# A change to a kernel

A Trainium2 kernel in raw Bass. Each change is traced through the code before it is run; then its result is given, and at the end why.

## The inputs

The reference program's inputs, by name, type and shape:

~~~text
x: float32 [3125, 128]
src: int32 [50000]
dst: int32 [50000]
edge_type_16: int32 [50000]
L0_gnn_eps: float32 [1]
L0_gnn_W1: float32 [128, 128]
L0_gnn_b1: float32 [128]
L0_gnn_W2: float32 [128, 128]
L0_gnn_b2: float32 [128]
L1_gnn_bases: float32 [8, 128, 128]
L1_gnn_coefficients: float32 [16, 8]
L1_gnn_w_self: float32 [128, 128]
~~~

## The kernel

This version passes the check below.

~~~python
import numpy as np
import concourse.bass as bass
from concourse import mybir
from contextlib import ExitStack
F32 = mybir.dt.float32
F16 = mybir.dt.float16
BF16 = mybir.dt.bfloat16
I32 = mybir.dt.int32
ALU = mybir.AluOpType
ACT = mybir.ActivationFunctionType
AX = mybir.AxisListType
N_NODES, N_EDGES, D, N_REL, N_BASES = 3125, 50000, 128, 16, 8
P = 128
TILES = 25
NP = N_NODES // TILES
DIV_MUL, DIV_SHIFT = 5243, 17
BUCKETS = -(-TILES // 2)
WIDE = 2 * NP
EC = 400
EP = N_EDGES // EC
SORTS = [(0, 0, 144, 13, 3), (0, 144, 256, 11, 4), (1, 0, 400, 5, 9)]
COLS = [cols for _, _, cols, _, _ in SORTS]
GROUP = [group for *_, group, _ in SORTS]
GROUPS = [groups for *_, groups in SORTS]
RING = [a * b for a, b in zip(GROUP, GROUPS)]
MOST = [(EP * cols + BUCKETS * (P - 1)) // P for cols in COLS]
ROUNDS = [-(-most // ring) for most, ring in zip(MOST, RING)]
CHUNKS = [rounds * ring for rounds, ring in zip(ROUNDS, RING)]
CHUNKS_BEFORE = [sum(CHUNKS[:s]) for s in range(3)]
COLS_BEFORE = [sum(COLS[:s]) for s in range(3)]
WIDEST = max(CHUNKS)
HOTS = [13, 22, 9]
assert all(ring % hots == 0 for ring, hots in zip(RING, HOTS))
GROW = [-(-group // 4) * 4 for group in GROUP]
BATCH = 8
BATCH_BUFS = 2
BESIDE_ROUNDS = [0, 3, 6]
ALONE_ROUND = [0, 0, 3]
PER_ROUND = [0] + [COLS[s] // (BATCH * BESIDE_ROUNDS[s]) // BATCH_BUFS * BATCH_BUFS for s in (1, 2)]
ALONE = [COLS[s] // BATCH - BESIDE_ROUNDS[s] * PER_ROUND[s] for s in range(3)]
BATCHES_BEFORE = [c // BATCH for c in COLS_BEFORE]
assert all(n % BATCH_BUFS == 0 for n in PER_ROUND) and all(c % BATCH == 0 for c in COLS)
BIG = 1000.0
PARTS_OF = 3
BANK = 512
BT = BANK // D
NBANK = -(-TILES // BT)
SPLIT = 112
EPS = 1e-5
ACT_FIRST = 5
BASES_FIRST = 4
Z_LAG = 4
def build(nc, x, src, dst, etype, eps, W1, b1, W2, b2, bases, coef, w_self, out):
    ctx = ExitStack()
    with ctx:
        def sb(name, shape, dt):
            return ctx.enter_context(nc.sbuf_tensor(name, shape, dt))
        def sem(name):
            return ctx.enter_context(nc.semaphore(name))
        h_table = nc.dram_tensor("h_table", [N_NODES, PARTS_OF * D], BF16).ap()
        z_table = nc.dram_tensor("z_table", [N_NODES * N_REL, D], F32).ap()
        iota_i = sb("iota_i", [P, BANK], I32)
        pidx_i = sb("pidx_i", [P, 4], I32)
        iota_f = sb("iota_f", [P, BANK], F32)
        iota_h = sb("iota_h", [P, BANK], F16)
        iota_run = sb("iota_run", [P, P, BATCH], F16)
        pidx = sb("pidx", [P, 4], F32)
        ident = sb("ident", [P, P], F32)
        before = sb("before", [P, P], F32)
        ones = sb("ones", [P, P], F32)
        zeros_h = sb("zeros_h", [P, P], F16)
        w1_sb = sb("w1_sb", [D, D], F32)
        w2_sb = sb("w2_sb", [D, D], F32)
        ws_sb = sb("ws_sb", [D, D], F32)
        wsT = sb("wsT", [D, D], F32)
        b1_sb = sb("b1_sb", [D, 1], F32)
        b2_sb = sb("b2_sb", [NP, 1, D], F32)
        eps1 = sb("eps1", [P, 1], F32)
        ident_eps = sb("ident_eps", [P, P], F32)
        coef_sb = sb("coef_sb", [P, N_REL * N_BASES], F32)
        bases_sb = sb("bases_sb", [D, N_BASES, D], F32)
        w_rel = sb("w_rel", [D, N_REL, D], F32)
        ends_i = [sb("dst_i", [EP, EC], I32), sb("src_i", [EP, EC], I32)]
        dst_i, src_i = ends_i
        type_i = sb("type_i", [EP, EC], I32)
        t0 = sb("t0", [EP, EC], I32)
        t1 = sb("t1", [EP, EC], I32)
        low_i = sb("low_i", [EP, EC], I32)
        bucket_h = sb("bucket_h", [EP, EC], F16)
        row_i = sb("row_i", [EP, EC], I32)
        scratch = sb("scratch", [P, BUCKETS * EC // 2], F32)
        member_flat = scratch[0:EP, :].bitcast(BF16)
        s0, s1, s2 = (scratch[:, i * WIDEST:(i + 1) * WIDEST].bitcast(I32) for i in range(3))
        pad_f = scratch[:, 3 * WIDEST:4 * WIDEST]
        spare = sb("spare", [P, 8240], F32)
        pos_i = sb("pos_i", [EP, EC], I32)
        chunk_f = [sb(f"chunk_f{l}", [EP, EC], F32) for l in range(2)]
        place_h = [sb(f"place_h{l}", [EP, EC], F16) for l in range(2)]
        code_a = [sb(f"code_a{l}", [EP, EC], F16) for l in range(2)]
        code_b = [sb(f"code_b{l}", [EP, EC], F32) for l in range(2)]
        count = sb("count", [EP, BUCKETS], F32)
        lower = sb("lower", [EP, BUCKETS], F32)
        adjust = sb("adjust", [EP, BUCKETS], F32)
        need_i = sb("need_i", [P, BUCKETS], I32)
        need_f = sb("need_f", [P, BUCKETS], F32)
        upto = sb("upto", [P, BUCKETS], F32)
        le_scr = sb("le_scr", [P, BUCKETS], F32)
        tile_of = sb("tile_of", [P, 4], F32)
        tile_off = [sb(f"tile_off{s}", [1, ROUNDS[s] * GROUPS[s], GROW[s]], I32) for s in range(3)]
        chunk_hot = sb("chunk_hot", [EP, BATCH_BUFS, BATCH, WIDEST], F16)
        place_hot = sb("place_hot", [EP, BATCH_BUFS, P, BATCH], F16)
        place_val_a = sb("place_val_a", [EP, BATCH_BUFS, P, BATCH], F16)
        place_val_b = sb("place_val_b", [EP, BATCH_BUFS, BATCH, P], F16)
        row_of = [sb(f"row_of{s}", [P, CHUNKS[s]], I32) for s in range(3)]
        key_of = [sb(f"key_of{s}", [P, CHUNKS[s]], F32) for s in range(3)]
        row_stage = sb("row_stage", [P, max(GROUPS), max(GROUP)], I32)
        gathered = sb("gathered", [P, RING[1] * PARTS_OF * D // 2], F32)
        gathered_of = [gathered[:, :].bitcast(BF16).rearrange("p (k j d) -> p k j d", j=PARTS_OF, d=D)] * 2 + [
            gathered[:, 0:RING[2] * D].rearrange("p (k d) -> p k d", d=D)]
        node_hot = sb("node_hot", [P, max(HOTS[1] // 2, HOTS[2]) * WIDE], F32)
        node_hot_of = [node_hot[:, :].bitcast(BF16).rearrange("p (k n) -> p k n", n=WIDE)] * 2 + [
            node_hot[:, 0:HOTS[2] * WIDE].rearrange("p (k n) -> p k n", n=WIDE)]
        x_sb = sb("x_sb", [NP, TILES, D], F32)
        h_sb = sb("h_sb", [NP, TILES, D], F32)
        stats = sb("stats", [NP, TILES, 6], F32)
        mv = sb("mv", [NP, TILES, 2], F32)
        sd = sb("sd", [NP, TILES], F32)
        rstd = sb("rstd", [NP, TILES], F32)
        shift = sb("shift", [NP, TILES], F32)
        row_sum = sb("row_sum", [NP, TILES], F32)
        square_sum = sb("square_sum", [NP, TILES], F32)
        neg_mean = sb("neg_mean", [NP, TILES, 1], F32)
        rstd0 = sb("rstd0", [NP, TILES, 1], F32)
        epsc = sb("epsc", [P, 1], F32)
        w_part = gathered[:, 0:N_REL * D].rearrange("p (r d) -> p r d", d=D)
        h_parts = gathered[0:NP, N_REL * D:N_REL * D + TILES * PARTS_OF * D // 2].bitcast(BF16).rearrange(
            "p (t j d) -> p t j d", j=PARTS_OF, d=D)
        featT = gathered[:, N_REL * D:N_REL * D + TILES * NP]
        rest = spare[0:NP, BUCKETS * COLS[0]:BUCKETS * COLS[0] + TILES * D].rearrange("p (t d) -> p t d", d=D)
        w_part_dve = spare[:, BUCKETS * EC:BUCKETS * EC + N_REL * D].rearrange("p (r d) -> p r d", d=D)
        z_stage = spare[0:NP, 0:4 * 1024].rearrange("p (s n) -> p s n", s=4)
        h2T = spare[:, 4096:4096 + TILES * NP]
        hidT = spare[:, 7224:7724]
        y_sum = spare[0:NP, 7724:7724 + BT * D].rearrange("p (t d) -> p t d", d=D)
        ps = ctx.enter_context(nc.psum_tensor("ps", [P, 8, BANK], F32))
        psf = ps[:, :, :].rearrange("p b c -> p (b c)")
        LASTB = NBANK - 1
        USED = NP
        pre_ps = ps[0:EP, 7, 448:448 + BUCKETS]
        tot_ps = ps[:, 7, 480:480 + BUCKETS]
        room = BANK - USED
        sort_regions = []
        for w in CHUNKS:
            parts = [(0, 0, w, ps[:, 7, 0:w]), (1, 0, min(w, room), ps[:, LASTB, USED:USED + min(w, room)])]
            if w > room:
                parts.append((1, room, w, ps[:, 7, w:w + w - room]))
            sort_regions.append(parts)
        ld_edge, ld_eps, ld_type, ld_x, ld_w, ld_c = sem("ld_edge"), sem("ld_eps"), sem("ld_type"), sem("ld_x"), sem("ld_w"), sem("ld_c")
        iota_done = sem("iota_done")
        consts_done = sem("consts_done")
        v = sem("v")
        a = sem("a")
        count_ready = sem("count_ready")
        prefix_done = sem("prefix_done")
        tileof_ready = sem("tileof_ready")
        tilerow_done = sem("tilerow_done")
        toff_ready = sem("toff_ready")
        place_ready = sem("place_ready")
        batch_ready = sem("batch_ready")
        val_ready = sem("val_ready")
        batch_used = sem("batch_used")
        sorted_read = sem("sorted_read")
        decoded = sem("decoded")
        staged = [[sem(f"staged{l}_{g}") for g in range(GROUPS[l])] for l in range(3)]
        begun = sem("begun")
        got = [[sem(f"got{l}_{g}") for g in range(GROUPS[l])] for l in range(3)]
        nhot_ready = sem("nhot_ready")
        nhot_used = sem("nhot_used")
        var_ready = sem("var_ready")
        sd_ready = sem("sd_ready")
        rstd0_ready = sem("rstd0_ready")
        centred = sem("centred")
        keys_decoded = sem("keys_decoded")
        parts_ready = sem("parts_ready")
        rest_ready = sem("rest_ready")
        eps_ready = sem("eps_ready")
        norm_ready = sem("norm_ready")
        h_ready = sem("h_ready")
        h_stored = sem("h_stored")
        rst_ready = sem("rst_ready")
        featT_ps = sem("featT_ps")
        featT_ready = sem("featT_ready")
        hid_ps = sem("hid_ps")
        hid_ready = sem("hid_ready")
        y_ps = sem("y_ps")
        y_used = sem("y_used")
        h2T_ps = sem("h2T_ps")
        h2T_ready = sem("h2T_ready")
        wsT_ps = sem("wsT_ps")
        wsT_ready = sem("wsT_ready")
        wrel_ready = sem("wrel_ready")
        z_ps = sem("z_ps")
        z_even, z_odd = sem("z_even"), sem("z_odd")
        z_stored = [sem(f"z_stored{s}") for s in range(4)]
        out_ready = sem("out_ready")
        out_stored = sem("out_stored")
        x_rows = x.rearrange("(p t) d -> p t d", t=TILES)
        h_rows = h_table.rearrange("(p t) (j d) -> p t j d", t=TILES, d=D)
        z_rows = z_table.rearrange("(p t r) d -> p t (r d)", t=TILES, r=N_REL)
        out_rows = out.rearrange("(p t) d -> p t d", t=TILES)
        PARTS = ((0, SPLIT), (SPLIT, NP))
        groups = [(BT * g, min(TILES, BT * (g + 1))) for g in range(NBANK)]
        def z_half(n):
            return psf[0:NP, (4 + 2 * (n % 2)) * BANK:(6 + 2 * (n % 2)) * BANK]
        def batches_alone(engine, s, sort_batch, first, last):
            turns = (last - first) // BATCH_BUFS
            if turns:
                with engine.Fori(0, turns) as r:
                    for b in range(BATCH_BUFS):
                        sort_batch(s, r * BATCH_BUFS + (first + b), (BATCHES_BEFORE[s] + first + b) % BATCH_BUFS)
            for b in range(first + turns * BATCH_BUFS, last):
                sort_batch(s, b, (BATCHES_BEFORE[s] + b) % BATCH_BUFS)
        def rounds_beside(engine, s, group_work, sort_batch, between=None):
            mid, per_round, alone = ALONE_ROUND[s + 1], PER_ROUND[s + 1], ALONE[s + 1]
            for r0, r1, taken in ((0, mid, 0), (mid, BESIDE_ROUNDS[s + 1], alone)):
                if r0 == r1:
                    continue
                if taken:
                    batches_alone(engine, s + 1, sort_batch, mid * per_round, mid * per_round + alone)
                    if between:
                        between()
                with engine.Fori(r0, r1) as r:
                    for g in range(GROUPS[s]):
                        group_work(s, g, r)
                        for b in range(g * per_round // GROUPS[s], (g + 1) * per_round // GROUPS[s]):
                            sort_batch(s + 1, r * per_round + (taken + b), (BATCHES_BEFORE[s + 1] + taken + b) % BATCH_BUFS)
        def rounds_rest(engine, s, group_work):
            beside = (BESIDE_ROUNDS + [0])[s + 1]
            if beside < ROUNDS[s]:
                with engine.Fori(beside, ROUNDS[s]) as r:
                    for g in range(GROUPS[s]):
                        group_work(s, g, r)
        block = ctx.enter_context(nc.Block())
        def stage_rows(sp, s):
            sp.wait_ge(decoded, s + 1)
            if s:
                for g in range(GROUPS[s]):
                    sp.wait_ge(nhot_used, CHUNKS_BEFORE[s] - RING[s - 1] + min((g + 1) * GROUP[s], RING[s - 1]) + RING[0])
                    sp.dma_start(row_stage[:, g, 0:GROUP[s]],
                                 row_of[s][:, g * GROUP[s]:(g + 1) * GROUP[s]]).then_inc(staged[s][g], 16)
            with nc.sync.Fori(min(s, 1), ROUNDS[s]) as r:
                for g in range(GROUPS[s]):
                    sp.wait_ge(nhot_used, r * RING[s] + (CHUNKS_BEFORE[s] + (g + 1) * GROUP[s] + RING[0] - RING[s]))
                    sp.dma_start(row_stage[:, g, 0:GROUP[s]],
                                 row_of[s][:, bass.ds(r * RING[s] + g * GROUP[s], GROUP[s])]).then_inc(staged[s][g], 16)
        @block.sync
        def _(sp):
            for t, d in ((dst_i, dst), (src_i, src)):
                sp.dma_start(t[:, :], d.rearrange("(p c) -> p c", c=EC)).then_inc(ld_edge, 16)
            for p0, p1 in PARTS:
                sp.dma_start(x_sb[p0:p1, :, :], x_rows[p0:p1, :, :]).then_inc(ld_x, 16)
            sp.dma_start(coef_sb[:, :], coef.rearrange("(o r) b -> o (r b)", o=1).to_broadcast([P, N_REL * N_BASES])).then_inc(ld_c, 16)
            sp.dma_start(bases_sb[:, :, :], bases.rearrange("b i o -> i b o")).then_inc(ld_c, 16)
            sp.dma_start(eps1[:, :], eps.rearrange("(o d) -> o d", o=1).to_broadcast([P, 1])).then_inc(ld_eps, 16)
            sp.dma_start(type_i[:, :], etype.rearrange("(p c) -> p c", c=EC)).then_inc(ld_type, 16)
            sp.dma_start(w1_sb[:, :], W1).then_inc(ld_w, 16)
            sp.dma_start(w2_sb[:, :], W2).then_inc(ld_w, 16)
            sp.dma_start(ws_sb[:, :], w_self).then_inc(ld_w, 16)
            sp.dma_start(b1_sb[:, :], b1.rearrange("(p o) -> p o", o=1)).then_inc(ld_w, 16)
            sp.dma_start(b2_sb[:, 0, :], b2.rearrange("(o d) -> o d", o=1).to_broadcast([NP, D])).then_inc(ld_w, 16)
            sp.wait_ge(parts_ready, PARTS_OF)
            for p0, p1 in PARTS:
                sp.dma_start(h_rows[p0:p1, :, :, :], h_parts[p0:p1, :, :, :]).then_inc(h_stored, 16)
            stage_rows(sp, 0)
            stage_rows(sp, 1)
            for t in range(TILES):
                for half in range(2):
                    slot = (2 * t + half) % 4
                    if half == 0:
                        sp.wait_ge(z_even, t + 1)
                    else:
                        sp.wait_ge(z_odd, t + 1)
                    for p0, p1 in PARTS:
                        sp.dma_start(z_rows[p0:p1, t, half * 1024:(half + 1) * 1024],
                                     z_stage[p0:p1, slot, :]).then_inc(z_stored[slot], 16)
            stage_rows(sp, 2)
            for g in range(NBANK):
                sp.wait_ge(out_ready, g + 1)
                a0, a1 = groups[g]
                for p0, p1 in PARTS:
                    sp.dma_start(out_rows[p0:p1, a0:a1, :], x_sb[p0:p1, a0:a1, :]).then_inc(out_stored, 16)
            sp.wait_ge(out_stored, 32 * NBANK)
        @block.gpsimd
        def _(pool):
            pool.iota(iota_i[:, :], [[1, BANK]], base=0, channel_multiplier=0).then_inc(iota_done, 1)
            pool.iota(pidx_i[:, :], [[P, 4]], base=0, channel_multiplier=1).then_inc(iota_done, 1)
            def add_bases(b0, b1):
                for b in range(b0, b1):
                    base = bases_sb[:, b:b + 1, :].to_broadcast([D, N_REL, D])
                    share = coef_sb[:, :].rearrange("p (r b) -> p r b", b=N_BASES)[:, :, b:b + 1].to_broadcast([D, N_REL, D])
                    pool.tensor_tensor((w_part if b else w_rel)[:, :, :], base, share, ALU.mult).then_inc(wrel_ready, 1)
                    if b:
                        pool.wait_ge(wrel_ready, 2 * b)
                        pool.tensor_tensor(w_rel[:, :, :], w_rel[:, :, :], w_part[:, :, :], ALU.add).then_inc(wrel_ready, 1)
                        pool.wait_ge(wrel_ready, 2 * b + 1)
            pool.wait_ge(ld_c, 32)
            add_bases(0, 3)
            pool.wait_ge(rstd0_ready, 1)
            pool.tensor_tensor(h_sb[:, :, :], x_sb[:, :, :], neg_mean[:, :, :].to_broadcast([NP, TILES, D]),
                               ALU.add).then_inc(centred, 1)
            pool.wait_ge(centred, 1)
            pool.tensor_tensor(h_sb[:, :, :], h_sb[:, :, :], rstd0[:, :, :].to_broadcast([NP, TILES, D]),
                               ALU.mult).then_inc(centred, 1)
            pool.wait_ge(parts_ready, 1)
            pool.tensor_tensor(rest[:, :, :], h_sb[:, :, :], h_parts[:, :, 0, :], ALU.subtract).then_inc(rest_ready, 1)
            pool.wait_ge(rest_ready, 1)
            pool.tensor_copy(h_parts[:, :, 1, :], rest[:, :, :]).then_inc(parts_ready, 1)
            pool.wait_ge(parts_ready, 2)
            pool.tensor_tensor(h_parts[:, :, 2, :], rest[:, :, :], h_parts[:, :, 1, :], ALU.subtract).then_inc(parts_ready, 1)
            add_bases(3, BASES_FIRST)
            for s in range(3):
                table = h_table if s < 2 else z_table
                if s == 2:
                    for q in range(3):
                        pool.wait_ge(z_stored[q], 32 * ((2 * TILES - q + 3) // 4))
                with nc.gpsimd.Fori(0, ROUNDS[s]) as r:
                    for g in range(GROUPS[s]):
                        if s < 2:
                            pool.wait_ge(h_stored, 32)
                        else:
                            pool.wait_ge(z_stored[3], 32 * ((2 * TILES - 3 + 3) // 4))
                        pool.wait_ge(staged[s][g], r * 16 + 16)
                        pool.sem_inc(begun, 1)
                        for i in range(GROUP[s]):
                            place = gathered_of[s][:, g * GROUP[s] + i]
                            pool.indirect_dma_start(
                                place.rearrange("p j d -> p (j d)") if s < 2 else place, None, table,
                                bass.IndirectOffsetOnAxis(ap=row_stage[:, g, i:i + 1], axis=0)).then_inc(got[s][g], 16)
        @block.scalar
        def _(act):
            done = 0
            def own(ins):
                nonlocal done
                ins.then_inc(a, 1)
                done += 1
                act.wait_ge(a, done)
            act.wait_ge(consts_done, 1)
            act.wait_ge(ld_x, 32)
            for t in range(TILES):
                last = nc.scalar.activation(h_sb[:, t, :], x_sb[:, t, :], ACT.Copy, accum_out=row_sum[:, t:t + 1])
            own(last)
            own(nc.scalar.activation(neg_mean[:, :, 0], row_sum[:, :], ACT.Copy, scale=-1.0 / D))
            for t in range(TILES):
                last = nc.scalar.activation(h_sb[:, t, :], x_sb[:, t, :], ACT.Square, bias=neg_mean[:, t, :],
                                            accum_out=square_sum[:, t:t + 1])
            own(last)
            nc.scalar.activation(sd[:, :], square_sum[:, :], ACT.Sqrt, bias=epsc[0:NP, :], scale=1.0 / D).then_inc(sd_ready, 1)
            def sort_batch(s, batch, buf):
                l, c0, *_ = SORTS[s]
                act.wait_ge(place_ready, batch + (BATCHES_BEFORE[s] + 1))
                for i in range(BATCH):
                    nc.scalar.activation(place_val_b[:, buf, i, :], place_hot[:, buf, :, i], ACT.Copy,
                                         scale=code_b[l][:, bass.ds(batch * BATCH + (c0 + i), 1)]).then_inc(val_ready, 1)
            for b in range(ACT_FIRST):
                sort_batch(0, b, b % BATCH_BUFS)
            act.wait_ge(centred, 2)
            nc.scalar.activation(h_sb[:, :, :], h_sb[:, :, :], ACT.Relu).then_inc(h_ready, 1)
            act.wait_ge(h_ready, 1)
            nc.scalar.copy(h_parts[:, :, 0, :], h_sb[:, :, :]).then_inc(parts_ready, 1)
            batches_alone(nc.scalar, 0, sort_batch, ACT_FIRST, ALONE[0])
            for s in (1, 2):
                batches_alone(nc.scalar, s, sort_batch, 0, COLS[s] // BATCH)
            def z_odd_copies(tiles):
                for t in tiles:
                    n = 2 * t + 1
                    act.wait_ge(z_ps, n + 1)
                    if n >= 4:
                        act.wait_ge(z_stored[n % 4], 32 * (n // 4))
                    nc.scalar.copy(z_stage[:, n % 4, :], z_half(n)).then_inc(z_odd, 1)
            for step in range(NBANK + Z_LAG):
                z_tiles = range(*groups[step - Z_LAG]) if step >= Z_LAG else ()
                g = step
                if 0 <= g < NBANK:
                    act.wait_ge(hid_ps, g + 1)
                    w = (groups[g][1] - groups[g][0]) * NP
                    nc.scalar.activation(hidT[:, 0:w], ps[:, 2, 0:w], ACT.Relu, bias=b1_sb[:, :]).then_inc(hid_ready, 1)
                g = step - 3
                if 0 <= g < NBANK:
                    a0, a1 = groups[g]
                    act.wait_ge(h2T_ps, g + 1)
                    nc.scalar.copy(h2T[:, a0 * NP:a1 * NP], ps[:, g % 2, 0:(a1 - a0) * NP]).then_inc(h2T_ready, 1)
                z_odd_copies(z_tiles[:2])
                g = step - 2
                if 0 <= g < NBANK:
                    act.wait_ge(norm_ready, g + 1)
                    for t in range(*groups[g]):
                        last = nc.scalar.activation(h_sb[:, t, :], x_sb[:, t, :], ACT.Relu, bias=shift[:, t:t + 1],
                                                    scale=rstd[:, t:t + 1])
                    last.then_inc(h_ready, 1)
                z_odd_copies(z_tiles[2:])
                g = step - 1
                if 0 <= g < NBANK:
                    a0, a1 = groups[g]
                    act.wait_ge(var_ready, g + 1)
                    nc.scalar.activation(sd[:, a0:a1], mv[:, a0:a1, 1], ACT.Sqrt, bias=epsc[0:NP, :]).then_inc(sd_ready, 1)
        @block.vector
        def _(dve):
            done = 0
            def own(ins):
                nonlocal done
                ins.then_inc(v, 1)
                done += 1
                dve.wait_ge(v, done)
            V = nc.vector
            dve.wait_ge(iota_done, 2)
            V.tensor_copy(iota_f[:, :], iota_i[:, :])
            V.tensor_copy(iota_h[:, :], iota_i[:, :])
            V.memset(ones[:, :], 1.0)
            V.memset(zeros_h[:, :], 0.0)
            V.memset(epsc[:, :], EPS)
            for l in range(2):
                V.memset(place_h[l][:, :], 0.0)
                V.memset(code_a[l][:, :], 0.0)
            V.tensor_copy(iota_run[:, :, :],
                          iota_i[:, 0:P].rearrange("p (v o) -> p v o", o=1).to_broadcast([P, P, BATCH]))
            own(V.tensor_copy(pidx[:, :], pidx_i[:, :]))
            V.tensor_scalar(ident[:, :], iota_f[:, 0:P], pidx[:, 0:1], None, ALU.is_equal)
            V.tensor_scalar(before[:, :], iota_f[:, 0:P], pidx[:, 0:1], None, ALU.is_gt).then_inc(consts_done, 1)
            def mean_var(a0, a1):
                for t in range(a0, a1):
                    last = V.bn_stats(stats[:, t, :], x_sb[:, t, :])
                own(last)
                for t in range(a0, a1):
                    last = V.bn_aggr(mv[:, t, :], stats[:, t, :])
                last.then_inc(var_ready, 1)
            dve.wait_ge(ld_edge, 32)
            def rank_views(s):
                l, c0, cols, *_ = SORTS[s]
                cs = slice(c0, c0 + cols)
                row = (src_i if l == 0 else row_i)[:, cs]
                member_f = member_flat[:, 0:BUCKETS * cols]
                running_f = spare[0:EP, 0:BUCKETS * cols]
                return l, cs, row, low_i[:, cs], t0[:, cs], t1[:, cs], member_f, running_f
            def rank_count(s):
                l, cs, row, low, scr0, scr1, member_f, running_f = rank_views(s)
                cols = COLS[s]
                key = ends_i[l][:, cs]
                member = member_f.rearrange("p (b c) -> p b c", c=cols)
                running = running_f.rearrange("p (b c) -> p b c", c=cols)
                if l == 1:
                    dve.wait_ge(ld_type, 16)
                    own(V.scalar_tensor_tensor(row, dst_i[:, cs], float(N_REL), type_i[:, cs], ALU.mult, ALU.add))
                own(V.tensor_scalar(scr0, key, float(DIV_MUL), None, ALU.mult))
                own(V.tensor_scalar(low, scr0, DIV_SHIFT, None, ALU.logical_shift_right))
                own(V.scalar_tensor_tensor(scr0, low, -float(TILES), key, ALU.mult, ALU.add))
                V.tensor_scalar(scr1, scr0, 1, None, ALU.bitwise_and)
                own(V.tensor_scalar(scr0, scr0, 1, None, ALU.logical_shift_right))
                own(V.scalar_tensor_tensor(low, scr1, float(NP), low, ALU.mult, ALU.add))
                own(V.tensor_copy(bucket_h[:, cs], scr0))
                for b in range(BUCKETS):
                    last = V.tensor_scalar(member[:, b, :], bucket_h[:, cs], float(b), None, ALU.is_equal)
                own(last)
                own(V.tensor_tensor_scan(running_f, member_f, member_f, 0.0, ALU.add, ALU.bypass))
                V.tensor_copy(count[:, 0:1], running[:, 0, cols - 1:cols])
                V.tensor_tensor(count[:, 1:BUCKETS], running[:, 1:BUCKETS, cols - 1], running[:, 0:BUCKETS - 1, cols - 1],
                                ALU.subtract).then_inc(count_ready, 1)
                dve.wait_ge(prefix_done, s + 1)
                dve.wait_ge(count_ready, s + 1)
                V.tensor_copy(lower[:, :], pre_ps)
                own(V.tensor_scalar(need_i[:, :], tot_ps, float(P - 1), None, ALU.add))
                own(V.tensor_scalar(need_i[:, :], need_i[:, :], 7, None, ALU.logical_shift_right))
                own(V.tensor_copy(need_f[:, :], need_i[:, :]))
                own(V.tensor_tensor_scan(upto[:, :], need_f[:, :], need_f[:, :], 0.0, ALU.add, ALU.bypass))
                for q in range(4):
                    own(V.tensor_scalar(le_scr[:, :], upto[:, :], pidx[:, q:q + 1], 0.0, ALU.is_le, ALU.add,
                                        accum_out=tile_of[:, q:q + 1]))
                V.tensor_scalar(tile_of[:, :], tile_of[:, :], float(BUCKETS - 1), float(2 * D), ALU.min, ALU.mult).then_inc(tileof_ready, 1)
                own(V.tensor_tensor(need_f[:, :], upto[:, :], need_f[:, :], ALU.subtract))
                own(V.scalar_tensor_tensor(adjust[:, :], need_f[0:EP, :], float(P), lower[:, :], ALU.mult, ALU.add))
                own(V.scalar_tensor_tensor(adjust[:, :], adjust[:, :], -1.0, count[:, :], ALU.add, ALU.add))
                own(V.tensor_tensor(adjust[:, :], adjust[:, :], running[:, :, cols - 1], ALU.subtract))
                dve.wait_ge(tilerow_done, s + 1)
                V.tensor_copy(tile_off[s][:, :, 0:GROUP[s]],
                              ps[0:1, 7, 0:CHUNKS[s]].rearrange("p (g i) -> p g i", i=GROUP[s])).then_inc(toff_ready, 1)
            def rank_place(s):
                l, cs, row, low, scr0, scr1, member_f, running_f = rank_views(s)
                spot = pos_i[:, cs]
                member = member_f.rearrange("p (b c) -> p b c", c=COLS[s])
                running = running_f.rearrange("p (b c) -> p b c", c=COLS[s])
                for b in range(BUCKETS):
                    last = V.scalar_tensor_tensor(running[:, b, :], running[:, b, :], adjust[:, b:b + 1], member[:, b, :],
                                                  ALU.add, ALU.mult)
                own(last)
                own(V.tensor_reduce(chunk_f[l][:, cs], running.rearrange("p b c -> p c b"), AX.X, ALU.add))
                own(V.tensor_copy(spot, chunk_f[l][:, cs]))
                V.tensor_scalar(scr0, spot, 7, None, ALU.logical_shift_right)
                own(V.tensor_scalar(scr1, spot, P - 1, None, ALU.bitwise_and))
                V.tensor_copy(chunk_f[l][:, cs], scr0)
                own(V.tensor_copy(place_h[l][:, cs], scr1))
                V.tensor_scalar(scr0, row, 8, 4, ALU.logical_shift_right, ALU.logical_shift_left)
                own(V.tensor_scalar(scr1, low, 4, None, ALU.logical_shift_right))
                own(V.scalar_tensor_tensor(scr0, scr0, 1.0, scr1, ALU.add, ALU.add))
                own(V.tensor_scalar(scr1, scr0, 2048.0, -4096.0, ALU.is_gt, ALU.mult))
                own(V.tensor_tensor(code_a[l][:, cs], scr0, scr1, ALU.add))
                V.tensor_scalar(scr0, row, 255, 4, ALU.bitwise_and, ALU.logical_shift_left)
                own(V.tensor_scalar(scr1, low, 15, None, ALU.bitwise_and))
                own(V.scalar_tensor_tensor(code_b[l][:, cs], scr0, -2048.0, scr1, ALU.add, ALU.add))
            def sort_batch(s, batch, buf):
                l, c0, *_ = SORTS[s]
                dve.wait_ge(batch_used, batch + (BATCHES_BEFORE[s] + 1))
                run = bass.ds(batch * BATCH + c0, BATCH)
                V.tensor_tensor(place_hot[:, buf, :, :], iota_run[0:EP, :, :],
                                place_h[l][:, run].rearrange("p (o c) -> p o c", o=1).to_broadcast([EP, P, BATCH]),
                                ALU.is_equal).then_inc(place_ready, 1)
                for i in range(BATCH):
                    V.tensor_scalar(chunk_hot[:, buf, i, 0:CHUNKS[s]], iota_h[0:EP, 0:CHUNKS[s]],
                                    chunk_f[l][:, bass.ds(batch * BATCH + (c0 + i), 1)], None, ALU.is_equal)
                dve.wait_ge(place_ready, batch + (BATCHES_BEFORE[s] + 1))
                V.tensor_tensor(place_val_a[:, buf, :, :], place_hot[:, buf, :, :],
                                code_a[l][:, run].rearrange("p (o c) -> p o c", o=1).to_broadcast([EP, P, BATCH]),
                                ALU.mult).then_inc(batch_ready, 1)
            def read_sorted(s):
                dve.wait_ge(batch_used, BATCH_BUFS + BATCHES_BEFORE[s] + COLS[s] // BATCH)
                if s:
                    dve.wait_ge(nhot_used, RING[0] + CHUNKS_BEFORE[s - 1] + BESIDE_ROUNDS[s] * RING[s - 1])
                w = CHUNKS[s]
                pa = ps[:, 7, 0:w]
                V.tensor_scalar(s0[:, 0:w], pa, -1.0, None, ALU.add)
                V.tensor_scalar(s2[:, 0:w], pa, 0.0, 4096.0, ALU.is_lt, ALU.mult)
                last = V.tensor_scalar(pad_f[:, 0:w], pa, 0.0, BIG, ALU.is_equal, ALU.mult)
                for k, c0, c1, where in sort_regions[s]:
                    if k == 1:
                        last = V.tensor_scalar(s1[:, c0:c1], where, 2048.0, None, ALU.add)
                last.then_inc(sorted_read, 1)
                dve.wait_ge(sorted_read, s + 1)
                if s < 2:
                    V.memset(ps[:, LASTB, USED:BANK], 0.0)
            def decode_rows(s):
                w = CHUNKS[s]
                own(V.tensor_tensor(s0[:, 0:w], s0[:, 0:w], s2[:, 0:w], ALU.add))
                own(V.tensor_scalar(s0[:, 0:w], s0[:, 0:w], 0.0, None, ALU.max))
                own(V.tensor_scalar(s2[:, 0:w], s0[:, 0:w], 4, 8, ALU.logical_shift_right, ALU.logical_shift_left))
                own(V.tensor_scalar(row_of[s][:, :], s1[:, 0:w], 4, None, ALU.logical_shift_right))
                V.tensor_tensor(row_of[s][:, :], row_of[s][:, :], s2[:, 0:w], ALU.add).then_inc(decoded, 1)
                dve.wait_ge(decoded, s + 1)
            def decode_keys(s):
                w = CHUNKS[s]
                own(V.tensor_scalar(s0[:, 0:w], s0[:, 0:w], 15, 4, ALU.bitwise_and, ALU.logical_shift_left))
                own(V.tensor_scalar(s1[:, 0:w], s1[:, 0:w], 15, None, ALU.bitwise_and))
                own(V.tensor_tensor(pad_f[:, 0:w], pad_f[:, 0:w], s0[:, 0:w], ALU.add))
                V.tensor_tensor(key_of[s][:, :], pad_f[:, 0:w], s1[:, 0:w], ALU.add).then_inc(keys_decoded, 1)
                dve.wait_ge(keys_decoded, s + 1)
            def node_hots(s, g, r):
                for i in range(GROUP[s]):
                    k = g * GROUP[s] + i
                    dve.wait_ge(nhot_used, r * RING[s] + (CHUNKS_BEFORE[s] + k + 1 + RING[0] - HOTS[s]))
                    V.tensor_scalar(node_hot_of[s][:, k % HOTS[s], :], (iota_h if s < 2 else iota_f)[:, 0:WIDE], key_of[s][:, bass.ds(r * RING[s] + k, 1)],
                                    None, ALU.is_equal).then_inc(nhot_ready, 1)
            def add_bases():
                dve.wait_ge(wrel_ready, 2 * BASES_FIRST - 1)
                for b in range(BASES_FIRST, N_BASES):
                    base = bases_sb[:, b:b + 1, :].to_broadcast([D, N_REL, D])
                    share = coef_sb[:, :].rearrange("p (r b) -> p r b", b=N_BASES)[:, :, b:b + 1].to_broadcast([D, N_REL, D])
                    own(V.tensor_tensor(w_part_dve[:, :, :], base, share, ALU.mult))
                    V.tensor_tensor(w_rel[:, :, :], w_rel[:, :, :], w_part_dve[:, :, :], ALU.add).then_inc(wrel_ready, 2)
                    dve.wait_ge(wrel_ready, 2 * b + 1)
            rank_count(0)
            rank_place(0)
            for b in range(BATCH_BUFS):
                sort_batch(0, b, b)
            dve.wait_ge(sd_ready, 1)
            V.reciprocal(rstd0[:, :, 0], sd[:, :]).then_inc(rstd0_ready, 1)
            batches_alone(nc.vector, 0, sort_batch, BATCH_BUFS, ALONE[0])
            read_sorted(0)
            decode_rows(0)
            decode_keys(0)
            dve.wait_ge(ld_eps, 16)
            own(V.tensor_scalar(eps1[:, :], eps1[:, :], 1.0, None, ALU.add))
            V.tensor_scalar(ident_eps[:, :], ident[:, :], eps1[:, :], None, ALU.mult).then_inc(eps_ready, 1)
            dve.wait_ge(parts_ready, PARTS_OF)
            rank_count(1)
            for s in (1, 2):
                rank_place(s)
                if s > 1:
                    dve.wait_ge(nhot_used, RING[0] + CHUNKS_BEFORE[s - 1])
                rounds_beside(nc.vector, s - 1, node_hots, sort_batch, add_bases if s == 2 else None)
                if s < 2:
                    read_sorted(s)
                    decode_rows(s)
                    decode_keys(s)
                    rounds_rest(nc.vector, s - 1, node_hots)
                    rank_count(s + 1)
            dve.wait_ge(nhot_used, RING[0] + CHUNKS_BEFORE[2])
            for g, (a0, a1) in enumerate(groups):
                n = min(WIDE, (a1 - a0) * NP)
                if g == LASTB:
                    dve.wait_ge(batch_used, BATCH_BUFS + BATCHES_BEFORE[2] + COLS[2] // BATCH)
                V.tensor_copy(featT[:, a0 * NP:a1 * NP].rearrange("p (b n) -> p b n", n=n),
                              ps[:, g, 0:(a1 - a0) * D].rearrange("p (b c) -> p b c", c=min(2, a1 - a0) * D)[:, :, 0:n]
                              ).then_inc(rst_ready, 1)
            read_sorted(2)
            def z_even_copies(tiles):
                for t in tiles:
                    n = 2 * t
                    dve.wait_ge(z_ps, n + 1)
                    if n >= 4:
                        dve.wait_ge(z_stored[n % 4], 32 * (n // 4))
                    V.tensor_copy(z_stage[:, n % 4, :], z_half(n)).then_inc(z_even, 1)
            for step in range(NBANK + Z_LAG):
                z_tiles = range(*groups[step - Z_LAG]) if step >= Z_LAG else ()
                z_even_copies(z_tiles[:2])
                if step == NBANK + 2:
                    decode_rows(2)
                if step == NBANK + 3:
                    decode_keys(2)
                g = step - 2
                if 0 <= g < NBANK:
                    a0, a1 = groups[g]
                    dve.wait_ge(sd_ready, g + 2)
                    own(V.reciprocal(rstd[:, a0:a1], sd[:, a0:a1]))
                    V.scalar_tensor_tensor(shift[:, a0:a1], mv[:, a0:a1, 0], -1.0, rstd[:, a0:a1],
                                           ALU.mult, ALU.mult).then_inc(norm_ready, 1)
                g = step - 1
                if 0 <= g < NBANK:
                    a0, a1 = groups[g]
                    y = y_sum[:, 0:a1 - a0, :]
                    dve.wait_ge(y_ps, g + 1)
                    V.tensor_tensor(y, ps[0:NP, 3, 0:(a1 - a0) * D].rearrange("p (t d) -> p t d", d=D),
                                    b2_sb[:, :, :].to_broadcast([NP, a1 - a0, D]), ALU.add).then_inc(y_used, 1)
                    dve.wait_ge(y_used, g + 1)
                    own(V.scalar_tensor_tensor(x_sb[:, a0:a1, :], y, 0.0, x_sb[:, a0:a1, :], ALU.max, ALU.add))
                    mean_var(a0, a1)
                z_even_copies(z_tiles[2:])
            dve.wait_ge(wsT_ps, 1)
            V.tensor_copy(wsT[:, :], ps[:, 7, 0:D]).then_inc(wsT_ready, 1)
            rounds_rest(nc.vector, 2, node_hots)
            dve.wait_ge(nhot_used, RING[0] + sum(CHUNKS))
            for g, (a0, a1) in enumerate(groups):
                V.tensor_tensor(x_sb[:, a0:a1, :], x_sb[:, a0:a1, :],
                                psf[0:NP, a0 * D:a1 * D].rearrange("p (t d) -> p t d", d=D), ALU.add).then_inc(out_ready, 1)
        @block.tensor
        def _(pe):
            T = nc.tensor
            pe.sem_inc(nhot_used, RING[0])
            pe.sem_inc(batch_used, BATCH_BUFS)
            pe.wait_ge(consts_done, 1)
            def zero_bank(b):
                return T.matmul(ps[:, b, :], zeros_h[:, :], iota_h[:, :], start=True, stop=False, skip_group_check=True)
            def rank_sums(l):
                pe.wait_ge(count_ready, l + 1)
                T.matmul(pre_ps, before[0:EP, 0:EP], count[:, :], start=True, stop=True)
                T.matmul(tot_ps, ones[0:EP, :], count[:, :], start=True, stop=True).then_inc(prefix_done, 1)
                pe.wait_ge(tileof_ready, l + 1)
                for q in range(-(-CHUNKS[l] // P)):
                    w = min(P, CHUNKS[l] - q * P)
                    last = T.matmul(ps[0:1, 7, q * P:q * P + w], tile_of[:, q:q + 1], ident[:, 0:w], start=True, stop=True)
                last.then_inc(tilerow_done, 1)
                pe.wait_ge(toff_ready, l + 1)
            def sort_batch(s, batch, buf):
                pe.wait_ge(batch_ready, batch + (BATCHES_BEFORE[s] + 1))
                for i in range(BATCH):
                    n = batch * BATCH + (COLS_BEFORE[s] + i + 1)
                    for k, c0, c1, where in sort_regions[s]:
                        if k:
                            pe.wait_ge(val_ready, n)
                        val = place_val_b[:, buf, i, :] if k else place_val_a[:, buf, :, i]
                        last = T.matmul(where, val, chunk_hot[:, buf, i, c0:c1], start=False, stop=False,
                                        skip_group_check=True)
                last.then_inc(batch_used, 1)
            def add_up(s, g, r):
                _, offs = nc.values_load_multi_w_load_instructions(
                    tile_off[s][0:1, bass.ds(r * GROUPS[s] + g, 1), 0:GROUP[s]].rearrange("p g i -> p (g i)"),
                    engines=[mybir.EngineType.PE], min_val=0, max_val=(BUCKETS - 1) * 2 * D,
                    skip_runtime_bounds_check_because="the row is cut to the last bucket")
                pe.wait_ge(got[s][g], r * (16 * GROUP[s]) + 16 * GROUP[s])
                for i in range(GROUP[s]):
                    k = g * GROUP[s] + i
                    pe.wait_ge(nhot_ready, r * RING[s] + (CHUNKS_BEFORE[s] + k + 1))
                    for half in range(2 if s == 2 else 0):
                        last = T.matmul(psf[0:NP, bass.ds(offs[i] + half * D, D)],
                                        node_hot_of[s][:, k % HOTS[s], half * NP:(half + 1) * NP], gathered_of[s][:, k, :],
                                        start=False, stop=False, skip_group_check=True)
                    for part in range(PARTS_OF if s < 2 else 0):
                        last = T.matmul(psf[:, bass.ds(offs[i], WIDE)], gathered_of[s][:, k, part, :],
                                        node_hot_of[s][:, k % HOTS[s], :], start=False, stop=False, skip_group_check=True)
                    last.then_inc(nhot_used, 1)
            rank_sums(0)
            for b in range(8):
                zero_bank(b)
            batches_alone(nc.tensor, 0, sort_batch, 0, ALONE[0])
            pe.wait_ge(decoded, 1)
            pe.wait_ge(h_ready, 1)
            pe.wait_ge(eps_ready, 1)
            for t in range(TILES):
                c = t // 2 * 2 * D + t % 2 * NP
                T.matmul(psf[:, c:c + NP], h_sb[:, t, :], ident_eps[0:NP, 0:NP], start=False, stop=False, skip_group_check=True)
            rank_sums(1)
            zero_bank(7)
            for s in (1, 2):
                rounds_beside(nc.tensor, s - 1, add_up, sort_batch)
                if s < 2:
                    pe.wait_ge(decoded, s + 1)
                    rounds_rest(nc.tensor, s - 1, add_up)
                    rank_sums(s + 1)
                    zero_bank(7)
            for step in range(NBANK + Z_LAG):
                g = step - 1
                if 0 <= g < NBANK:
                    a0, a1 = groups[g]
                    pe.wait_ge(hid_ready, g + 1)
                    pe.wait_ge(rst_ready, 4)
                    if g:
                        pe.wait_ge(y_used, g)
                    for t in range(a0, a1):
                        c = (t - a0) * D
                        last = T.matmul(ps[0:NP, 3, c:c + D], hidT[:, (t - a0) * NP:(t - a0 + 1) * NP], w2_sb[:, :],
                                        start=True, stop=True)
                    last.then_inc(y_ps, 1)
                g = step
                if 0 <= g < NBANK:
                    w = (groups[g][1] - groups[g][0]) * NP
                    pe.wait_ge(rst_ready, max(g + 1, 3))
                    pe.wait_ge(ld_w, 80)
                    if g:
                        pe.wait_ge(hid_ready, g)
                    T.matmul(ps[:, 2, 0:w], w1_sb[:, :], featT[:, groups[g][0] * NP:groups[g][1] * NP], start=True, stop=True).then_inc(hid_ps, 1)
                g = step - 3
                if 0 <= g < NBANK:
                    a0, a1 = groups[g]
                    pe.wait_ge(h_ready, g + 2)
                    if g >= 2:
                        pe.wait_ge(h2T_ready, g - 1)
                    for t in range(a0, a1):
                        last = T.transpose(ps[:, g % 2, (t - a0) * NP:(t - a0 + 1) * NP], h_sb[:, t, :], ident[0:NP, 0:NP])
                    last.then_inc(h2T_ps, 1)
                g = step - Z_LAG
                if 0 <= g < NBANK:
                    pe.wait_ge(h2T_ready, g + 1)
                    pe.wait_ge(rst_ready, NBANK)
                    pe.wait_ge(sorted_read, 3)
                    pe.wait_ge(wrel_ready, 2 * N_BASES - 1)
                    for t in range(*groups[g]):
                        for half in range(2):
                            if t:
                                pe.wait_ge(z_odd if half else z_even, t)
                            for q in range(2):
                                last = T.matmul(z_half(half)[:, q * BANK:(q + 1) * BANK], h2T[:, t * NP:(t + 1) * NP],
                                                w_rel[:, half * 8 + q * 4:half * 8 + q * 4 + 4, :], start=True, stop=True)
                            last.then_inc(z_ps, 1)
            pe.wait_ge(z_even, TILES)
            pe.wait_ge(z_odd, TILES)
            pe.wait_ge(ld_w, 80)
            T.transpose(ps[:, 7, 0:D], ws_sb[:, :], ident[:, :]).then_inc(wsT_ps, 1)
            pe.wait_ge(wsT_ready, 1)
            pe.wait_ge(y_used, NBANK)
            for b in range(NBANK):
                zero_bank(b)
            for t in range(TILES):
                T.matmul(psf[0:NP, t * D:(t + 1) * D], h2T[:, t * NP:(t + 1) * NP], wsT[:, :], start=False, stop=False,
                         skip_group_check=True)
            rounds_rest(nc.tensor, 2, add_up)
_INS = ["x", "src", "dst", "edge_type_16", "L0_gnn_eps", "L0_gnn_W1", "L0_gnn_b1", "L0_gnn_W2", "L0_gnn_b2",
        "L1_gnn_bases", "L1_gnn_coefficients", "L1_gnn_w_self"]
def kernel(**inputs):
    import concourse.bacc as _bacc
    from concourse.bass_utils import run_bass_kernel_spmd as _run
    nc = _bacc.Bacc("TRN2", target_bir_lowering=False, num_devices=1)
    arrays, args = {}, []
    for name in _INS:
        a = np.ascontiguousarray(inputs[name])
        arrays[f"in_{name}"] = a
        args.append(nc.dram_tensor(f"in_{name}", a.shape, mybir.dt.from_np(a.dtype), kind="ExternalInput").ap())
    out = nc.dram_tensor("out", (N_NODES, D), F32, kind="ExternalOutput").ap()
    build(nc, *args, out)
    r = _run(nc, [arrays], core_ids=[0])
    return r.results[0]["out"]
~~~

## The check

Each version is built for the chip and then run in the instruction-level simulator with its race detector on. The run must end, and the outputs must be finite and agree with the reference within bounds. A version can fail by a data race, a semaphore race, a deadlock, NaN or inf, wrong values, a read of memory that it has not written, or a refusal by the build. The simulator fills memory that was never written with NaN and refuses most reads of bytes that still belong to an earlier tile.

## Change 1, to the kernel above

~~~diff
--- before.py
+++ after.py
@@ -18,7 +18,7 @@
 WIDE = 2 * NP
 EC = 400
 EP = N_EDGES // EC
-SORTS = [(0, 0, 144, 13, 3), (0, 144, 256, 11, 4), (1, 0, 400, 5, 9)]
+SORTS = [(0, 0, 144, 13, 3), (0, 144, 256, 4, 11), (1, 0, 400, 5, 9)]
 COLS = [cols for _, _, cols, _, _ in SORTS]
 GROUP = [group for *_, group, _ in SORTS]
 GROUPS = [groups for *_, groups in SORTS]
@@ -113,7 +113,7 @@
         place_val_b = sb("place_val_b", [EP, BATCH_BUFS, BATCH, P], F16)
         row_of = [sb(f"row_of{s}", [P, CHUNKS[s]], I32) for s in range(3)]
         key_of = [sb(f"key_of{s}", [P, CHUNKS[s]], F32) for s in range(3)]
-        row_stage = sb("row_stage", [P, max(GROUPS), max(GROUP)], I32)
+        row_stage = [sb(f"row_stage{s}", [P, GROUPS[s], GROUP[s]], I32) for s in range(3)]
         gathered = sb("gathered", [P, RING[1] * PARTS_OF * D // 2], F32)
         gathered_of = [gathered[:, :].bitcast(BF16).rearrange("p (k j d) -> p k j d", j=PARTS_OF, d=D)] * 2 + [
             gathered[:, 0:RING[2] * D].rearrange("p (k d) -> p k d", d=D)]
@@ -188,8 +188,6 @@
         h_ready = sem("h_ready")
         h_stored = sem("h_stored")
         rst_ready = sem("rst_ready")
-        featT_ps = sem("featT_ps")
-        featT_ready = sem("featT_ready")
         hid_ps = sem("hid_ps")
         hid_ready = sem("hid_ready")
         y_ps = sem("y_ps")
@@ -232,7 +230,8 @@
                 with engine.Fori(r0, r1) as r:
                     for g in range(GROUPS[s]):
                         group_work(s, g, r)
-                        for b in range(g * per_round // GROUPS[s], (g + 1) * per_round // GROUPS[s]):
+                        b0, b1 = (min(n, GROUPS[s] - 1) * per_round // (GROUPS[s] - 1) for n in (g, g + 1))
+                        for b in range(b0, b1):
                             sort_batch(s + 1, r * per_round + (taken + b), (BATCHES_BEFORE[s + 1] + taken + b) % BATCH_BUFS)
         def rounds_rest(engine, s, group_work):
             beside = (BESIDE_ROUNDS + [0])[s + 1]
@@ -246,12 +245,12 @@
             if s:
                 for g in range(GROUPS[s]):
                     sp.wait_ge(nhot_used, CHUNKS_BEFORE[s] - RING[s - 1] + min((g + 1) * GROUP[s], RING[s - 1]) + RING[0])
-                    sp.dma_start(row_stage[:, g, 0:GROUP[s]],
+                    sp.dma_start(row_stage[s][:, g, :],
                                  row_of[s][:, g * GROUP[s]:(g + 1) * GROUP[s]]).then_inc(staged[s][g], 16)
             with nc.sync.Fori(min(s, 1), ROUNDS[s]) as r:
                 for g in range(GROUPS[s]):
                     sp.wait_ge(nhot_used, r * RING[s] + (CHUNKS_BEFORE[s] + (g + 1) * GROUP[s] + RING[0] - RING[s]))
-                    sp.dma_start(row_stage[:, g, 0:GROUP[s]],
+                    sp.dma_start(row_stage[s][:, g, :],
                                  row_of[s][:, bass.ds(r * RING[s] + g * GROUP[s], GROUP[s])]).then_inc(staged[s][g], 16)
         @block.sync
         def _(sp):
@@ -335,7 +334,7 @@
                             place = gathered_of[s][:, g * GROUP[s] + i]
                             pool.indirect_dma_start(
                                 place.rearrange("p j d -> p (j d)") if s < 2 else place, None, table,
-                                bass.IndirectOffsetOnAxis(ap=row_stage[:, g, i:i + 1], axis=0)).then_inc(got[s][g], 16)
+                                bass.IndirectOffsetOnAxis(ap=row_stage[s][:, g, i:i + 1], axis=0)).then_inc(got[s][g], 16)
         @block.scalar
         def _(act):
             done = 0
~~~

### Trace

1. Hunks in order.
 - `SORTS[1]` goes from group 11, groups 4 to group 4, groups 11. This touches `GROUP`, `GROUPS`, `RING`, `GROW`, `tile_off[1]`, `staged[1]`, `got[1]`.
 - `row_stage` becomes three tensors `[P, GROUPS[s], GROUP[s]]`.
 - The semaphores `featT_ps` and `featT_ready` go.
 - `rounds_beside` splits `per_round` over `GROUPS[s] - 1` groups, used by the vector and tensor queues.
 - `stage_rows` (two DMAs) and the gather's offset operand name `row_stage[s]`.

2. Derived constants. RING = [39, 44, 45], as before. MOST[1] = (32000+1651)//128 = 262, ROUNDS[1] = 6, CHUNKS = [156, 264, 405]; none of them move. `ring % hots`: 39%13, 44%22 and 45%9 are all 0. GROW becomes [16, 4, 8]. PER_ROUND = [0, 10, 8] and ALONE = [18, 2, 2] do not depend on GROUP. `gathered` keeps 44*192 words.

3. Space. `row_stage` was 9*13*4 = 468 bytes per partition; now 156+176+180 = 512. `tile_off1` goes from 24*12*4 = 1152 to 66*4*4 = 1056. The net change is -52 bytes before padding. Everything together is about 200,500 bytes against about 212,800 usable, so padding of two extra tensors does not matter. Semaphores: `staged` and `got` have 23 each, about 100 in all. `featT_ps` and `featT_ready` have no other use; `featT` itself is a view and stays.

4. `tile_off[1]` layout. The write is `tile_off[s][:, :, 0:GROUP[s]]` from `ps[0:1, 7, 0:264]` split as 66 groups of 4, and the tile is [1, 66, 4]. PE reads row `r * GROUPS[s] + g`: r=0,g=0 is chunks 0..3; r=2,g=5 is row 27, chunks 108..111 = 2*44+5*4; r=5,g=10 is row 65, chunks 260..263. This matches `key_of` at `r * RING + k`. PE waits `toff_ready` before it loads. The load gives 4 offsets, 44 per round body as before.

5. Does the new batch split cover each batch once? For s=0, per_round 10, divisor 2: g=0 gives 0..5, g=1 gives 5..10, g=2 gives 10..10. For s=1, per_round 8, divisor 10: the bounds over g=0..11 are 0,0,1,2,3,4,4,5,6,7,8,8. All 8 appear once, in order. Buffer parity: sort 1 has 18 before, taken 2, `r*10` even; sort 2 has 50 before, taken 0 or 2, `r*8` even. The static buffer index therefore agrees with the running batch number, and ACT's `batches_alone` uses that number too.

6. Can the new split deadlock? DVE does `node_hots(g)` and then the batches; PE does `add_up(g)` and then the same batches. A DVE batch waits `batch_used >= batch + before + 1`, which with the initial 2 is the batch two earlier. Five batches in s=0, g=0 need PE past `add_up(0)`. That needs hots already made and gathers from Pool, whose staging waits only on `nhot_used` and `decoded`, never on batches. `node_hots(1)` needs chunks of group 0 used, which PE does before its batches. No cycle.

7. Batch buffer reuse. `place_hot[buf]` is rewritten after batch_used of the former batch, and PE passed `val_ready` for it, so ACT's reads are done. The argument does not depend on how many batches sit in a group.

8. The last group now has no batches behind it, so does any DVE read rely on `batch_used` alone? `read_sorted(1)` reads banks 7 and 6; add-ups may write bank 6. It also waits `nhot_used >= 39 + 0 + 117`, all three beside rounds, including group 2 of round 2. After that PE stops at `decoded` 2. For sort 2, the feature copies wait `nhot_used >= 39+420` first, and bank 6 also waits on all batches. Both orders hold, so no bank is accessed by two engines unordered.

9. First-round staging for s=1: `nhot_used >= 156 - 39 + min(4(g+1), 39) + 39`. Net of the initial 39, g=0 requires 121 chunks consumed: slots 0..3 of s=0's last round (117..120). g=8 requires 153, slots up to 35. g=9 and g=10 require 156; slots 36..43 are free then. Slot size is equal for s=0 and s=1. The gather into a slot therefore follows its last read.

10. Would offsets be overwritten under a running gather? With one shared tensor, s=1, g=1 staged at 8 consumed would write `row_stage[:,1]`, while s=0 group 1 (slots 13..25) may still be gathering. The Trainium skill (DMA page) gives no order between DMAs other than the completion semaphore. Here s=1 writes `row_stage[1]`, a different tensor, so the hazard is absent.

11. Later rounds: the wait `r*44 + 156 + 4(g+1) + 39 - 44` for r=1 and g=0 means 160 consumed, exactly s=1's first group. PE's use followed `got[1][0] >= 64`, so all four gathers finished and read their offsets. At r=5,g=10 it is 156+220 = 376 consumed, and round 4's group ends at 156+5*44 = 376. The `got` count per round is 4*16 = 64 with wait `r*64+64`; only one round of a group is in flight, so no later DMA can fill in the count. `staged[1][g]` has the same property, with totals 16 to 96.

12. For s=2 the prelude waits 420-44+min(5(g+1),44)+39, unchanged in value. `row_stage[2]` is first written there before Pool reads it under `staged[2][g]`. Each new tensor is written in full per group: `[:, g, :]` has 13, 4 or 5 columns, the same as the source slice.

13. `node_hot` with groups of 4: slot k%22, k=20..23 is slots 20, 21, 0, 1, spanning a wrap inside a group. The wait for k=22 in round 0 is 156+23+39-22, so 157 consumed: chunk k=0 used. The wait is per chunk, so group boundaries do not matter. Switch from s=0's 13-slot cycle: `dve.wait_ge(nhot_used, RING[0] + CHUNKS_BEFORE[1])` precedes `rounds_beside` for s=1. PE needs nothing further ahead than the current group, 4 ≤ 22.

14. Operands: the DMA source `row_of[1][:, ds(.., 4)]` is [128,4] int32, and the offset operand is [128,1]. Divisors are 2 and 10, never zero; `rounds_rest` does not use the split. PE holds more address arithmetic per loop body (11 loads rather than 4), but s=2's body has 9 loads of 5 values.

15. No fault was found. The riskiest new access is the s=1 staging and gather during s=0's last round. It is closed by the separate `row_stage[s]` together with the `min((g + 1) * GROUP[s], RING[s - 1])` wait. Residual risk lies in build limits on registers for the PE loop, which the lines do not show. The forecast is a pass.

Verdict before the run: it passes the check (chance of passing: 90 in 100).

### Result

The version passed the check.

## Why change 1 passed

A near version failed with a data race:

~~~text
RaceCondition: Single-core race (core 0)
WRITE(row_stage) without proper synchronization with prior op READ(row_stage) that updates got0_1 to 640, but this WRITE only waited on got0_1 >= 624. The current op is SDMA packets on HWDGE queue of SP (qSPDynamicHW) engines 0,1,2,3,4,5,6,7,8,9,10,11,12,13,14,15 (#28 on engine 0).
Prior Instruction I-614 :  PL DMACopy out=[dt.bfloat16@gathered_set+4992:[[16896, 128], [1, 384]]] in=[dt.bfloat16@h_table_set:[[384, 3125], [1, 384]], dt.int32@row_stage_set+13:[[143, 128], [1, 1]], R[Pool_last_index_612]] queue=qPoolDynamic mode=Copy oob_is_err=True cce_op=AluOpType.bypass single_packet=False ant_dge_precooked=False  update:S[got0_1]+=16
[cut]
~~~

From that version to this one:

~~~diff
--- before.py
+++ after.py
@@ -114,5 +114,5 @@
         row_of = [sb(f"row_of{s}", [P, CHUNKS[s]], I32) for s in range(3)]
         key_of = [sb(f"key_of{s}", [P, CHUNKS[s]], F32) for s in range(3)]
-        row_stage = sb("row_stage", [P, max(GROUPS), max(GROUP)], I32)
+        row_stage = [sb(f"row_stage{s}", [P, GROUPS[s], GROUP[s]], I32) for s in range(3)]
         gathered = sb("gathered", [P, RING[1] * PARTS_OF * D // 2], F32)
         gathered_of = [gathered[:, :].bitcast(BF16).rearrange("p (k j d) -> p k j d", j=PARTS_OF, d=D)] * 2 + [
@@ -246,10 +246,10 @@
                 for g in range(GROUPS[s]):
                     sp.wait_ge(nhot_used, CHUNKS_BEFORE[s] - RING[s - 1] + min((g + 1) * GROUP[s], RING[s - 1]) + RING[0])
-                    sp.dma_start(row_stage[:, g, 0:GROUP[s]],
+                    sp.dma_start(row_stage[s][:, g, :],
                                  row_of[s][:, g * GROUP[s]:(g + 1) * GROUP[s]]).then_inc(staged[s][g], 16)
             with nc.sync.Fori(min(s, 1), ROUNDS[s]) as r:
                 for g in range(GROUPS[s]):
                     sp.wait_ge(nhot_used, r * RING[s] + (CHUNKS_BEFORE[s] + (g + 1) * GROUP[s] + RING[0] - RING[s]))
-                    sp.dma_start(row_stage[:, g, 0:GROUP[s]],
+                    sp.dma_start(row_stage[s][:, g, :],
                                  row_of[s][:, bass.ds(r * RING[s] + g * GROUP[s], GROUP[s])]).then_inc(staged[s][g], 16)
         @block.sync
@@ -335,5 +335,5 @@
                             pool.indirect_dma_start(
                                 place.rearrange("p j d -> p (j d)") if s < 2 else place, None, table,
-                                bass.IndirectOffsetOnAxis(ap=row_stage[:, g, i:i + 1], axis=0)).then_inc(got[s][g], 16)
+                                bass.IndirectOffsetOnAxis(ap=row_stage[s][:, g, i:i + 1], axis=0)).then_inc(got[s][g], 16)
         @block.scalar
         def _(act):
~~~

The easiest place to break is the handover from sort 0 to sort 1. Staging for `s=1` starts inside sort 0's last round, on `min((g + 1) * GROUP[s], RING[s - 1])`. With `GROUP[1]` = 4, `g=1` waits for only 117+8 = 125 consumed chunks. Those 8 belong to sort 0's group 0, so PE has not yet passed the last-round wait on `got[0][1]`.

The near version kept one shared `row_stage`. Its message fits: the read at `row_stage_set+13` is row 1, column 0. 624 is 3 rounds × 13 gathers × 16, and 640 is the first gather of the fourth round. The write is likely the `s=1`, `g=1` staging DMA, since its operand is cut. By the same count `g=2`, at 12 consumed, was exposed too (not run).

In the starting kernel groups of 11 protected these lines: `g=1` waited for 22 and `g=2` for 33. PE had by then passed `got` for groups 1 (from slot 13) and 2 (from slot 26).

Here `row_stage[s][:, g, :]` sends the early writes to another tensor. The gathered slots stay guarded by the `nhot_used` wait. The rule is that an offset row may be rewritten only after the gathers that read it complete. The message shows it, and the DMA page makes the completion semaphore the only ordering.

On a chip. No chip run of this version is shown, and a pass in the simulator leaves that open.

The trace in hindsight. Step 10 decided it: it found that a shared tensor would let `s=1`, `g=1` overwrite offsets at 8 consumed chunks while `s=0` group 1 may still gather. That is the pair the near message fits. Step 9 closed the `gathered` slots: 121 for `g=0`, 153 for `g=8`, 156 for `g=9` and `g=10`. Recounts of chunks (156, 264, 405), batch bounds, the 512 bytes of `row_stage` and the round 5 wait of 376 agree with the code. Step 10 did not name `g=2`, which has the same exposure in the shared form. The pass settles step 15's doubt about PE registers for this build, and the batch order of step 6 in the simulator.

To carry over. When a group size shrinks in a ring whose next phase starts early, recount for each group whether the early wait still covers the last readers of every buffer indexed by group number, the index staging as well as the data slots. A wait that frees data slots need not free offset rows of a different width.
